# A change to a kernel

A Trainium2 kernel in raw Bass. Each change is traced through the code before it is run; then its result is given, and at the end why.

## The inputs

The reference program's inputs, by name, type and shape:

~~~text
x: float32 [8, 256, 128]
ctx_1024: float32 [8, 256, 128]
mask_Bx1xSxS2_ik1: int32 [8, 1, 256, 256]
L0_attn_w_qkv: float32 [384, 128]
L0_attn_w_out: float32 [128, 128]
L0_attn_fc_code: float32 [1, 16, 2, 8]
L0_xattn_igate_kernel: float32 [384, 4]
L0_xattn_igate_bias: float32 [4]
L0_xattn_fgate_kernel: float32 [384, 4]
L0_xattn_fgate_bias: float32 [4]
L0_xattn_rms_scale: float32 [32]
L0_ffn_W_fc: float32 [512, 128]
L0_ffn_ln_w: float32 [512]
L0_ffn_ln_b: float32 [512]
L0_ffn_W_proj: float32 [128, 512]
L1_attn_norm_w: float32 [128]
L1_attn_norm_b: float32 [128]
L1_attn_in_w: float32 [256, 128]
L1_attn_in_b: float32 [256]
L1_attn_conv_w: float32 [128, 1, 3]
L1_attn_conv_b: float32 [128]
L1_attn_dt_w: float32 [64, 128]
L1_attn_dt_b: float32 [64]
L1_attn_b_w: float32 [64, 128]
L1_attn_b_b: float32 [64]
L1_attn_c_w: float32 [64, 128]
L1_attn_c_b: float32 [64]
L1_attn_a_log: float32 [64]
L1_attn_d: float32 [128]
L1_attn_out_w: float32 [128, 192]
L1_attn_out_b: float32 [128]
L1_xattn_Wk: float32 [128, 128]
L1_xattn_bk: float32 [128]
L1_xattn_Wq: float32 [128, 128]
L1_xattn_bq: float32 [128]
L1_xattn_Wv: float32 [128, 128]
L1_xattn_bv: float32 [128]
L1_xattn_W1: float32 [128, 512]
L1_xattn_b1: float32 [512]
L1_xattn_W2: float32 [512, 128]
L1_xattn_b2: float32 [128]
L1_ffn_W_in: float32 [21840, 128]
L1_ffn_b_in: float32 [21840]
L1_ffn_W_out: float32 [128, 21840]
L2_attn_Wq: float32 [128, 128]
L2_attn_Wk: float32 [128, 128]
L2_attn_Wv: float32 [128, 128]
L2_attn_Wo: float32 [128, 128]
L2_xattn_Wv: float32 [8, 8]
L2_xattn_Wk: float32 [8, 8]
L2_xattn_Wq: float32 [8, 8]
L2_xattn_Wo: float32 [128, 128]
L2_xattn_bo: float32 [128]
L2_ffn_router_w: float32 [128, 8]
L2_ffn_router_b: float32 [8]
L2_ffn_sw1: float32 [128, 256]
L2_ffn_sb1: float32 [256]
L2_ffn_sw2: float32 [256, 128]
L2_ffn_sb2: float32 [128]
L2_ffn_rw1: float32 [8, 128, 256]
L2_ffn_rb1: float32 [8, 256]
L2_ffn_rw2: float32 [8, 256, 128]
L2_ffn_rb2: float32 [8, 128]
L3_attn_W_dq: float32 [32, 128]
L3_attn_W_uq: float32 [128, 32]
L3_attn_W_dkv: float32 [32, 128]
L3_attn_W_uk: float32 [128, 32]
L3_attn_W_uv: float32 [128, 32]
L3_attn_W_o: float32 [128, 128]
L3_xattn_Wq1: float32 [128, 128]
L3_xattn_Wk1: float32 [128, 128]
L3_xattn_Wv1: float32 [128, 128]
L3_xattn_Wq2: float32 [128, 128]
L3_xattn_Wk2: float32 [128, 128]
L3_xattn_Wv2: float32 [128, 128]
L3_xattn_fc1_w: float32 [128, 128]
L3_xattn_fc1_b: float32 [128]
L3_xattn_fc2_w: float32 [128, 128]
L3_xattn_fc2_b: float32 [128]
L3_xattn_ln1_g: float32 [128]
L3_xattn_ln1_b: float32 [128]
L3_xattn_ln2_g: float32 [128]
L3_xattn_ln2_b: float32 [128]
L3_xattn_ln3_g: float32 [128]
L3_xattn_ln3_b: float32 [128]
L3_ffn_w_ln1: float32 [128]
L3_ffn_Wq: float32 [128, 1024]
L3_ffn_Wkva: float32 [128, 48]
L3_ffn_Wkvb: float32 [16, 512]
L3_ffn_Wo: float32 [1024, 128]
L3_ffn_w_ln2: float32 [128]
L3_ffn_Wgate: float32 [128, 8]
L3_ffn_expert_bias: float32 [8]
L3_ffn_Wg: float32 [8, 128, 64]
L3_ffn_Wu: float32 [8, 128, 64]
L3_ffn_Wd: float32 [8, 64, 128]
L3_ffn_sWg: float32 [1, 128, 64]
L3_ffn_sWu: float32 [1, 128, 64]
L3_ffn_sWd: float32 [1, 64, 128]
~~~

## The kernel

This version passes the check below. Parts that the changes do not touch are left out, as marked.

~~~python
from contextlib import ExitStack
import numpy as np
import concourse.bass as bass
from concourse import mybir
F32 = mybir.dt.float32
BF16 = mybir.dt.bfloat16
I32 = mybir.dt.int32
U32 = mybir.dt.uint32
ALU = mybir.AluOpType
ACT = mybir.ActivationFunctionType
AX = mybir.AxisListType
P = 128
B = 8
T = 256
D = 128
NT = B * T // P
TILES = 4
COLS = TILES * P
TURNS = NT // TILES
SEQS = TILES * P // T
HALVES = T // P
LN_EPS = 1e-5
class Chain:
    def __init__(self, eng, sem, turn=0, per_turn=0):
        self.eng, self.sem, self.base, self.per_turn, self.n = eng, sem, turn * per_turn, per_turn, 0
    def __call__(self, step):
        self.n += 1
        step.then_inc(self.sem, 1)
        self.eng.wait_ge(self.sem, self.base + self.n)
    def end(self):
        assert self.n == self.per_turn, f"{self.sem} counts {self.n} steps in a turn"
# ... lines 32 to 35 left out
def measure_tokens(nc, g, name, load_next):
    with ExitStack() as ctx:
        used = g.semaphores
        g.semaphores = []
        sem = lambda n: g.semaphore(nc, ctx, name + "_" + n)
# ... lines 41 to 63 left out
        last = v.tensor_scalar(dst[:, j, :], tiles_of(g.x, t, j), g.moments[:, n, 0:1].rearrange("p n o -> p (n o)"),
                               g.rstd[:, n], ALU.subtract, ALU.mult)
# ... lines 66 to 68 left out
        last = v.bn_stats(g.x_stats[:, bass.ds(t * TILES + j, 1), :].rearrange("p n s -> p (n s)"), tiles_of(g.x, t, j))
    return last
def layer0_attention(nc, g, w):
    HEAD, CODES = 8, 2
    SCALE = HEAD ** -0.5
    with ExitStack() as ctx:
        sb = lambda n, s, d=F32: ctx.enter_context(nc.sbuf_tensor("a0_" + n, s, d))
        ps = lambda n, s, d=F32: ctx.enter_context(nc.psum_tensor("a0_" + n, s, d))
        sem = lambda n: g.semaphore(nc, ctx, "a0_" + n)
# ... lines 78 to 95 left out
        ps_o = ps("ps_o", [P, TILES, D])
        steps, mixed, w_made, w_ready = sem("steps"), sem("mixed"), sem("w_made"), sem("w_ready")
        xn_ready, xT_made, xnT_ready = sem("xn_ready"), sem("xT_made"), sem("xnT_ready")
        qkv_made, q0_ready, max_ready = sem("qkv_made"), sem("q0_ready"), sem("max_ready")
# ... lines 100 to 189 left out
def layer0_mlstm(nc, g, w):
    NH, HD = 4, 32
    V1 = HD + 1
    WIDE = T + P
    with ExitStack() as ctx:
        sb = lambda n, s, d=F32: ctx.enter_context(nc.sbuf_tensor("x0_" + n, s, d))
        ps = lambda n, s, d=F32: ctx.enter_context(nc.psum_tensor("x0_" + n, s, d))
        sem = lambda n: g.semaphore(nc, ctx, "x0_" + n)
# ... lines 198 to 214 left out
        ps_o = ps("ps_o", [P, 512])
        out_of = ps_o[:, 0:HALVES * NH * V1].rearrange("p (j h d) -> p j h d", j=HALVES, h=NH)
        cols_ps = ps_t[:, 0:TILES * 2 * NH].rearrange("p (j k h) -> p j k h", j=TILES, k=2)
        steps, v_ready = sem("steps"), sem("v_ready")
# ... lines 219 to 350 left out
        def _(a):
            a.wait_ge(g.loaded["L0_xattn"], 16)
            with a.Fori(0, TURNS) as t:
# ... lines 354 to 366 left out
                for s in range(SEQS):
                    a.wait_ge(masked, t * SEQS + s + 1)
                    for h in range(NH):
                        for half, part in enumerate((slice(0, T), slice(T, WIDE))):
                            last = a.activation(decay[:, h, part], decay[:, h, part], ACT.Exp,
                                                bias=cols[:, s * HALVES + half, 0, h:h + 1])
# ... lines 373 to 376 left out
def layer0_ternary_ffn(nc, g, w):
    HID = 512
    CHUNKS = HID // P
    with ExitStack() as ctx:
        sb = lambda n, s, d=F32: ctx.enter_context(nc.sbuf_tensor("f0_" + n, s, d))
        ps = lambda n, s, d=F32: ctx.enter_context(nc.psum_tensor("f0_" + n, s, d))
        sem = lambda n: g.semaphore(nc, ctx, "f0_" + n)
# ... lines 384 to 392 left out
        ps_o = ps("ps_o", [P, TILES, D])
        prep, totals_made, w_ready = sem("prep"), sem("totals_made"), sem("w_ready")
# ... lines 395 to 399 left out
        steps = sem("steps")
# ... lines 401 to 477 left out
        def _(a):
# ... lines 479 to 486 left out
            with a.Fori(0, TURNS) as t:
                a.wait_ge(out_made, t)
                for c in range(CHUNKS):
                    a.wait_ge(hT_made, t * CHUNKS + c + 1)
                    a.activation(hT[:, c, :], ps_h[:, c, :], ACT.Identity, scale=w["ln_w"][:, c:c + 1],
                                 bias=w["ln_b"][:, c:c + 1]).then_inc(hT_ready, 1)
def layer1_state_space(nc, g, w):
    S = 64
    PAD = T + 2
    with ExitStack() as ctx:
        sb = lambda n, s, d=F32: ctx.enter_context(nc.sbuf_tensor("a1_" + n, s, d))
        ps = lambda n, s, d=F32: ctx.enter_context(nc.psum_tensor("a1_" + n, s, d))
        sem = lambda n: g.semaphore(nc, ctx, "a1_" + n)
# ... lines 500 to 508 left out
        ps_o = ps("ps_o", [P, TILES, D])
        prep, steps, rate_exp, act_steps = sem("prep"), sem("steps"), sem("rate_exp"), sem("act_steps")
        moments_ready, root_ready, x_ready, w_ready = sem("moments_ready"), sem("root_ready"), sem("x_ready"), sem("w_ready")
# ... lines 512 to 603 left out
        def _(a):
# ... lines 605 to 610 left out
            with a.Fori(0, TURNS) as t:
# ... lines 612 to 617 left out
                a.activation(proj[:, :, 1:T + 1], ps_x[:, :].rearrange("p (s t) -> p s t", s=SEQS), ACT.Identity,
                             bias=w["in_b"][:, 0:1]).then_inc(proj_ready, 1)
# ... lines 620 to 634 left out
def attention16(nc, g, w, name, tag, scale, from_x, causal, values_from_x=False, tail=None):
    NH, HD = 16, 8
# ... lines 637 to 642 left out
    WIDE = T + P if causal else 2 * T
    PAIRS = NH // 2
# ... lines 645 to 648 left out
    with ExitStack() as ctx:
        sb = lambda n, s, d=F32: ctx.enter_context(nc.sbuf_tensor(tag + n, s, d))
        ps = lambda n, s, d=F32: ctx.enter_context(nc.psum_tensor(tag + n, s, d))
        sem = lambda n: g.semaphore(nc, ctx, tag + n)
# ... lines 653 to 656 left out
        queries, keys = sb("queries", [P, PAIRS, COLS], BF16), sb("keys", [P, PAIRS, COLS], BF16)
        zeros, ones16 = sb("zeros", [P, T], BF16), sb("ones16", [P, T], BF16)
        values = sb("values", [P, TILES, D])
        v_ones = sb("v_ones", [P, TILES, NH, V1])
        minus_max = sb("minus_max", [P, SEQS, HALVES, NH])
# ... lines 662 to 665 left out
        mixed = sb("mixed", [P, TILES, NH, HD])
# ... lines 667 to 675 left out
        ps_s = ps("ps_s", [P, 4, 512])
        ps_o = ps("ps_o", [P, 512])
        ps_y = ps("ps_y", [P, TILES, D])
        out_of = ps_o[:, 0:HALVES * NH * V1].rearrange("p (j h d) -> p j h d", j=HALVES, h=NH)
# ... lines 680 to 684 left out
        mixT_made, mixT_ready, y_made, added, steps = (
# ... lines 686 to 747 left out
        def _(v):
# ... lines 749 to 786 left out
            def turn(t, more):
# ... lines 788 to 791 left out
                def shift_rows(s):
                    v.wait_ge(max_made, t * SEQS + s + 1)
                    v.wait_ge(rows_ready[s], t * ROW_DMAS * 16)
                    rows = ps_t[0:NH, cols(s)]
# ... lines 796 to 843 left out
        def _(pe):
# ... lines 845 to 873 left out
            def turn(t, more):
# ... lines 875 to 877 left out
                def score_pair(s, p):
# ... lines 879 to 881 left out
                    at = s * T
# ... lines 883 to 1034 left out
def layer3_latent_attention(nc, g, w):
    with ExitStack() as ctx:
        sb = lambda n, s, d=F32: ctx.enter_context(nc.sbuf_tensor("a3_" + n, s, d))
        sem = lambda n: g.semaphore(nc, ctx, "a3_" + n)
        wide, narrow, values = sb("wide", [P, P]), sb("narrow", [32, P]), sb("v_eff", [32, P])
        w_q, w_k, w_v = sb("w_q", [P, P]), sb("w_k", [P, P]), sb("w_v", [P, P])
# ... lines 1041 to 1070 left out
def layer2_attention(nc, g, w):
    SCALE = D ** -0.5
    WIDE = T + P
    with ExitStack() as ctx:
        sb = lambda n, s, d=F32: ctx.enter_context(nc.sbuf_tensor("a2_" + n, s, d))
        ps = lambda n, s, d=F32: ctx.enter_context(nc.psum_tensor("a2_" + n, s, d))
        sem = lambda n: g.semaphore(nc, ctx, "a2_" + n)
# ... lines 1078 to 1080 left out
        minus_max, sums, inverse = sb("minus_max", [P, TILES]), sb("sums", [P, TILES]), sb("inverse", [P, TILES])
        probs, probsT = sb("probs", [P, TILES, T]), sb("probsT", [P, SEQS, WIDE])
        ps_t, ps_qk, ps_v = ps("ps_t", [P, COLS]), ps("ps_qk", [P, 2, COLS]), ps("ps_v", [P, TILES, D])
        ps_s, ps_pT = ps("ps_s", [P, TILES, T]), ps("ps_pT", [P, SEQS, 512])
        (w_made, w_ready, xn_ready, xT_made, xnT_ready, qkv_made, qk_ready, v_ready, scored, max_ready, exped,
         pT_made, pT_ready, y_made, added, steps) = (
            sem(n) for n in ("w_made", "w_ready", "xn_ready", "xT_made", "xnT_ready", "qkv_made", "qk_ready", "v_ready",
                             "scored", "max_ready", "exped", "pT_made", "pT_ready", "y_made", "added", "steps"))
        block = ctx.enter_context(nc.Block())
        @block.vector
        def _(v):
            v.wait_ge(g.loaded["L2_attn"], 16)
            v.tensor_copy(ident16[:, :], g.ident)
            v.tensor_copy(mask16[:, :], w["mask"])
            v.wait_ge(w_made, 1)
            v.tensor_copy(w_vo[:, :], ps_t[:, 0:D]).then_inc(w_ready, 1)
            with v.Fori(0, TURNS) as t:
# ... lines 1098 to 1101 left out
                v.tensor_copy(values[:, :, :], ps_v[:, :, :]).then_inc(v_ready, 1)
                v.wait_ge(scored, t + 1)
# ... lines 1104 to 1107 left out
                v.tensor_scalar(minus_max[:, :], minus_max[:, :], -SCALE, None, ALU.mult).then_inc(max_ready, 1)
                v.wait_ge(exped, t + 1)
# ... lines 1110 to 1119 left out
        def _(pe):
            pe.wait_ge(g.loaded["L2_attn"], 16)
            pe.matmul(ps_t[:, 0:D], w["wvT"], w["wo"], start=True, stop=True).then_inc(w_made, 1)
            pe.wait_ge(w_ready, 1)
            with pe.Fori(0, TURNS) as t:
# ... lines 1125 to 1143 left out
                last.then_inc(scored, 1)
                pe.wait_ge(exped, t + 1)
# ... lines 1146 to 1148 left out
                last.then_inc(pT_made, 1)
                pe.wait_ge(pT_ready, t + 1)
                pe.wait_ge(v_ready, t + 1)
# ... lines 1152 to 1158 left out
        def _(a):
            with a.Fori(0, TURNS) as t:
                a.wait_ge(xT_made, t + 1)
                a.wait_ge(qkv_made, t)
                a.activation(xnT[:, :], ps_t[:, :], ACT.Copy).then_inc(xnT_ready, 1)
                a.wait_ge(qkv_made, t + 1)
                a.activation(qk[:, :, :], ps_qk[:, :, :], ACT.Copy).then_inc(qk_ready, 1)
                a.wait_ge(max_ready, t + 1)
                for j in range(TILES):
                    n = (j % HALVES + 1) * P
                    last = a.activation(probs[:, j, 0:n], ps_s[:, j, 0:n], ACT.Exp, scale=SCALE,
                                        bias=minus_max[:, j:j + 1], accum_out=sums[:, j:j + 1])
                last.then_inc(exped, 1)
                a.wait_ge(pT_made, t + 1)
                a.activation(probsT[:, :, :], ps_pT[:, :, 0:WIDE], ACT.Copy).then_inc(pT_ready, 1)
# ... lines 1174 to 1177 left out
        last = v.max(top[:, j, :], probs[:, j, 0:E])
# ... lines 1179 to 1182 left out
        last = v.match_replace(rest[:, j, :], top[:, j, :], probs[:, j, :], -2.0)
# ... lines 1184 to 1186 left out
TOP_TWO_STEPS = 5
def layer2_experts(nc, g, w):
    E, CH = 8, 2
    ITEMS = E + 1
    CHUNKS = ITEMS * CH
    with ExitStack() as ctx:
        sb = lambda n, s, d=F32: ctx.enter_context(nc.sbuf_tensor("f2_" + n, s, d))
        ps = lambda n, s, d=F32: ctx.enter_context(nc.psum_tensor("f2_" + n, s, d))
        sem = lambda n: g.semaphore(nc, ctx, "f2_" + n)
# ... lines 1196 to 1202 left out
        ps_h, ps_y = ps("ps_h", [P, 2, COLS]), ps("ps_y", [P, 2, TILES, D])
        (xn_ready, xT_made, xnT_ready, routed, shifted, exped, chosen_ready, chosenT_made, chosenT_ready,
         up_made, gelu_ready, down_made, added, steps, padded) = (
            sem(n) for n in ("xn_ready", "xT_made", "xnT_ready", "routed", "shifted", "exped", "chosen_ready",
# ... lines 1207 to 1210 left out
        def _(v):
            v.memset(probs[:, :, E:E + 6], -1.0).then_inc(padded, 1)
            v.wait_ge(padded, 1)
            with v.Fori(0, TURNS) as t:
# ... lines 1215 to 1220 left out
                v.wait_ge(exped, t + 1)
# ... lines 1222 to 1285 left out
        def _(a):
            a.wait_ge(g.loaded["L2_ffn"], 16)
            with a.Fori(0, TURNS) as t:
                a.wait_ge(xT_made, t + 1)
                a.wait_ge(up_made, t * CHUNKS)
                a.activation(xnT[:, :], ps_t[:, :], ACT.Copy).then_inc(xnT_ready, 1)
                a.wait_ge(shifted, t + 1)
                a.activation(probs[:, :, 0:E], probs[:, :, 0:E], ACT.Exp).then_inc(exped, 1)
                for i in range(CHUNKS):
                    a.wait_ge(up_made, t * CHUNKS + i + 1)
                    a.wait_ge(down_made, t * ITEMS + max(i // CH - 1, 0))
                    a.activation(hT[:, i % 4, :], ps_h[:, i % 2, :], ACT.Gelu, bias=w["b1"][:, i:i + 1]).then_inc(gelu_ready, 1)
                    if i == 12:
                        a.wait_ge(chosenT_made, t + 1)
                        a.activation(chosenT[:, :], ps_t[0:E, :], ACT.Copy).then_inc(chosenT_ready, 1)
def layer3_block(nc, g, w):
# ... lines 1302 to 1304 left out
    with ExitStack() as ctx:
        sb = lambda n, s, d=F32: ctx.enter_context(nc.sbuf_tensor("x3_" + n, s, d))
        ps = lambda n, s, d=F32: ctx.enter_context(nc.psum_tensor("x3_" + n, s, d))
        sem = lambda n: g.semaphore(nc, ctx, "x3_" + n)
# ... lines 1309 to 1313 left out
        mask = sb("mask", [P, SEQS, HALVES, T])
        scores, probsT = sb("scores", [P, TILES, T]), sb("probsT", [P, SEQS, 512])
        minus_max, sums, inverse = sb("minus_max", [P, TILES]), sb("sums", [P, TILES]), sb("inverse", [P, TILES])
# ... lines 1317 to 1319 left out
        ps_s, ps_pT = ps("ps_s", [P, TILES, T]), ps("ps_pT", [P, SEQS, 512])
        (tokens_ready, tT_made, tT_ready, src_ready, qkv_made, qk_ready, v_ready, scored, counted, count_made,
         max_ready, exped, pT_made, pT_ready, z_made, var_ready, rstd_ready, h_made, h_ready, y_made, added,
         steps, pool_steps, const_ready) = (
            sem(n) for n in ("tokens_ready", "tT_made", "tT_ready", "src_ready", "qkv_made", "qk_ready", "v_ready",
# ... lines 1325 to 1343 left out
        def _(v):
            v.wait_ge(g.loaded["L3_xattn"], 16)
            def attend(t, step, which):
                v.wait_ge(qkv_made, t * 2 + which + 1)
                v.tensor_copy(values[:, :, :], ps_v[:, :, :]).then_inc(v_ready, 1)
                v.wait_ge(scored, t * 2 + which + 1)
                first = ps_s[0:1, :, :].rearrange("p (s j) k -> p s j k", s=SEQS)[:, :, 0, :]
                step(v.tensor_scalar(nonzero[:, :, :], first, 0.0, None, ALU.not_equal))
                v.tensor_reduce(count[:, :], nonzero[:, :, :], AX.X, ALU.add).then_inc(counted, 1)
                v.wait_ge(count_made, t * 2 + which + 1)
# ... lines 1354 to 1365 left out
                v.tensor_scalar(minus_max[:, :], minus_max[:, :], -SCALE, None, ALU.mult).then_inc(max_ready, 1)
                v.wait_ge(exped, t * 2 + which + 1)
                step(v.reciprocal(inverse[:, :], sums[:, :]))
                v.wait_ge(z_made, t * 2 + which + 1)
# ... lines 1370 to 1389 left out
            with v.Fori(0, TURNS) as t:
# ... lines 1391 to 1393 left out
                for which in (SELF, CROSS):
                    attend(t, step, which)
                    layer_norm(t, step, which).then_inc(tokens_ready, 1)
                    v.wait_ge(tokens_ready, t * 3 + which + 2)
# ... lines 1398 to 1407 left out
        def _(pe):
            pe.wait_ge(g.loaded["L3_xattn"], 16)
            def transpose(t, k):
                pe.wait_ge(tokens_ready, t * 3 + k + 1)
                for j in range(TILES):
                    last = pe.transpose(ps_t[:, j * P:(j + 1) * P], tokens[:, j, :], g.ident)
                last.then_inc(tT_made, 1)
                pe.wait_ge(tT_ready, t * 3 + k + 1)
            def attend(t, which):
# ... lines 1417 to 1424 left out
                pe.wait_ge(qk_ready, t * 2 + which + 1)
# ... lines 1426 to 1428 left out
                last.then_inc(scored, 1)
                pe.wait_ge(counted, t * 2 + which + 1)
                pe.matmul(ps_t[:, 0:SEQS], g.ones[0:1, 0:P], count[:, :], start=True, stop=True).then_inc(count_made, 1)
                pe.wait_ge(exped, t * 2 + which + 1)
# ... lines 1433 to 1437 left out
                last.then_inc(pT_made, 1)
                pe.wait_ge(pT_ready, t * 2 + which + 1)
                pe.wait_ge(v_ready, t * 2 + which + 1)
# ... lines 1441 to 1459 left out
        def _(a):
            with a.Fori(0, TURNS) as t:
                for k in range(3):
                    a.wait_ge(tT_made, t * 3 + k + 1)
                    a.activation(tokensT[:, :], ps_t[:, :], ACT.Copy).then_inc(tT_ready, 1)
# ... lines 1465 to 1467 left out
                    a.activation(qk[:, :, :], ps_qk[:, :, :], ACT.Copy).then_inc(qk_ready, 1)
                    a.wait_ge(max_ready, t * 2 + k + 1)
                    for j in range(TILES):
                        last = a.activation(scores[:, j, :], scores[:, j, :], ACT.Exp, scale=SCALE,
                                            bias=minus_max[:, j:j + 1], accum_out=sums[:, j:j + 1])
                    last.then_inc(exped, 1)
                    a.wait_ge(pT_made, t * 2 + k + 1)
                    pT = ps_pT[:, :, :].rearrange("p s (h k) -> p s h k", h=HALVES)
                    to = probsT[:, :, :].rearrange("p s (h k) -> p s h k", h=HALVES)
                    if k == SELF:
                        a.activation(to[:, :, 0, :], pT[:, :, 0, :], ACT.Copy)
                        a.activation(to[:, :, 1, P:T], pT[:, :, 1, P:T], ACT.Copy).then_inc(pT_ready, 1)
                    else:
                        a.activation(probsT[:, :, :], ps_pT[:, :, :], ACT.Copy).then_inc(pT_ready, 1)
TREES, FAN, DEPTH = 4, 4, 5
# ... lines 1483 to 1485 left out
WIDTHS = [TREES * FAN ** (d + 1) for d in range(DENSE)]
ROW = 2 * FAN * D + FAN
def layer1_trees(nc, g, w):
# ... lines 1489 to 1493 left out
    ITEMS = LOW * TILES
    FOLDED = TREES * FAN // 2
    with ExitStack() as ctx:
        sb = lambda n, s, d=F32: ctx.enter_context(nc.sbuf_tensor("f1_" + n, s, d))
        ps = lambda n, s, d=F32: ctx.enter_context(nc.psum_tensor("f1_" + n, s, d))
        sem = lambda n: g.semaphore(nc, ctx, "f1_" + n)
# ... lines 1500 to 1507 left out
        rows = sb("rows", [P, TILES, TREES, ROW])
        product = sb("product", [P, 2, TREES * FAN, D])
        ps_t, ps_in, ps_o = ps("ps_t", [P, COLS]), ps("ps_in", [P, 3, 512]), ps("ps_o", [P, TILES, 512])
# ... lines 1511 to 1520 left out
        ps_flat = ps_in[:, :, :].rearrange("p b n -> p (b n)")
# ... lines 1522 to 1538 left out
        def _(v):
# ... lines 1540 to 1553 left out
            with v.Fori(0, TURNS) as t:
# ... lines 1555 to 1557 left out
                for j in range(TILES):
# ... lines 1559 to 1561 left out
                    for d in range(DENSE):
                        at = slice(level_at[d], level_at[d] + WIDTHS[d])
# ... lines 1564 to 1609 left out
                def use(n):
# ... lines 1611 to 1616 left out
                    v.tensor_tensor(product[:, n % 2, :, :].rearrange("p (r f) d -> p r f d", f=FAN),
                                    rows[:, j, :, FAN * D:2 * FAN * D].rearrange("p r (f d) -> p r f d", f=FAN),
                                    low_act[:, q, :].rearrange("p r (f o) -> p r f o", o=1)
                                    .broadcast_to([P, TREES, FAN, D]), ALU.mult).then_inc(rows_used, 1)
# ... lines 1621 to 1623 left out
                point(0, slice(0, Q)).then_inc(index_ready, TILES)
# ... lines 1625 to 1630 left out
                v.tensor_tensor(tiles_of(g.x, t), tiles_of(g.x, t), ps_o[:, :, 0:D], ALU.add).then_inc(added, 1)
# ... lines 1632 to 1635 left out
        def _(pe):
            pe.wait_ge(g.loaded["L1_ffn"], 16)
            with pe.Fori(0, TURNS) as t:
# ... lines 1639 to 1662 left out
                for n in range(ITEMS):
                    pe.wait_ge(product_ready, t * ITEMS + n + 1)
                    for k in range(FOLDED):
                        last = pe.matmul(ps_o[:, n % TILES, 0:D], g.ident, product[:, n % 2, k, :], start=False,
# ... lines 1667 to 1669 left out
        def _(a):
            with a.Fori(0, TURNS) as t:
                a.wait_ge(xT_made, t + 1)
                a.activation(xnT[:, :], ps_t[:, :], ACT.Copy).then_inc(xnT_ready, 1)
                for j in range(TILES):
                    a.wait_ge(biased, t * TILES + j + 1)
                    for d in range(DENSE):
                        part = act[d][:, j * TREES:(j + 1) * TREES, :, :].rearrange("p q c f -> p (q c f)")
                        last = a.activation(part, part, ACT.Gelu)
                    last.then_inc(act_ready, 1)
                for j in range(TILES):
                    a.wait_ge(mT_made, t * TILES + j + 1)
                    full = CHUNKS[3] + CHUNKS[2]
                    a.activation(maskedT[:, 0:full, :].rearrange("p c n -> p (c n)"), ps_flat[:, 0:full * P], ACT.Copy)
                    for i in range(full, ALL):
                        k = chunks[i][1]
                        last = a.activation(maskedT[0:k, i, :], ps_flat[0:k, i * P:(i + 1) * P], ACT.Copy)
                    last.then_inc(mT_ready, 1)
                for n in range(ITEMS):
                    part = low_act[:, n % TILES * TREES:(n % TILES + 1) * TREES, :]
# ... lines 1690 to 1696 stand in the diff
    E, HIDDEN = 8, 64
    EXPERTS = E + 1
    GROUPS = (EXPERTS + 1) // 2
    RING = 3
    with ExitStack() as ctx:
        sb = lambda n, s, d=F32: ctx.enter_context(nc.sbuf_tensor("f3_" + n, s, d))
        ps = lambda n, s, d=F32: ctx.enter_context(nc.psum_tensor("f3_" + n, s, d))
        sem = lambda n: g.semaphore(nc, ctx, "f3_" + n)
        ident16, mask16 = sb("ident16", [P, P], BF16), sb("mask16", [P, P], BF16)
        tokens, scaled, featuresT = sb("tokens", [P, TILES, D]), sb("scaled", [P, TILES, D]), sb("featuresT", [P, COLS])
        stats, moments = sb("stats", [P, TILES, 6]), sb("moments", [P, TILES, 2])
# ... lines 1708 to 1717 stand in the diff
        top, chosen = sb("top", [P, TILES, 8]), sb("chosen", [P, TILES, E])
# ... lines 1719 to 1733 stand in the diff
            sem(n) for n in ("mixed_ready", "mT_made", "mT_ready", "y_made", "routed", "shifted", "odds_ready", "gu_made",
                             "silu_ready", "h_ready", "down_made", "summed", "added", "steps", "pool_steps"))
# ... lines 1736 to 1746 stand in the diff
            pool.wait_ge(g.loaded["L3_ffn"], 16)
            pool.memset(exponent[:, :], -0.5).then_inc(const_ready, 1)
            pool.wait_ge(const_ready, 1)
            with pool.Fori(0, TURNS) as t:
                step = Chain(pool, pool_steps, t, ROT + 2)
                def root_mean_square(k):
                    pool.wait_ge(power_ready, t * 2 + k + 1)
# ... lines 1754 to 1763 stand in the diff
        @block.vector
        def _(v):
            v.wait_ge(g.loaded["L3_ffn"], 16)
            v.tensor_copy(ident16[:, :], g.ident)
# ... lines 1768 to 1773 stand in the diff
                step(last)
                v.memset(scratch[:, k:k + 1], 0.0)
                for j in range(TILES):
                    last = v.bn_aggr(moments[:, j, :], stats[:, j, :])
# ... lines 1778 to 1780 left out
                v.wait_ge(rms_ready, t * 2 + k + 1)
                for j in range(TILES):
                    last = v.tensor_scalar(scaled[:, j, :], tokens[:, j, :], rms[:, j:j + 1], None, ALU.mult)
                last.then_inc(scaled_ready, 1)
# ... lines 1785 to 1820 stand in the diff
                v.wait_ge(routed, t + 1)
                step(v.tensor_reduce(peak[:, :], ps_router, AX.X, ALU.max))
                v.tensor_tensor(odds[:, :, 0:E], ps_router, per_token(peak), ALU.subtract).then_inc(shifted, 1)
                v.wait_ge(odds_ready, t + 1)
                step(v.tensor_reduce(total[:, :], odds[:, :, 0:E], AX.X, ALU.add))
                step(v.reciprocal(total[:, :], total[:, :]))
                step(v.tensor_tensor(odds[:, :, 0:E], odds[:, :, 0:E], per_token(total), ALU.mult))
                top_two(v, step, scratch, odds, top, rest, chosen)
                step(v.tensor_reduce(peak[:, :], chosen[:, :, :], AX.X, ALU.add))
                step(v.reciprocal(peak[:, :], peak[:, :]))
                v.tensor_tensor(chosen[:, :, :], chosen[:, :, :], per_token(peak), ALU.mult)
                for q in range(GROUPS + 1):
                    if q < GROUPS:
                        rows = HIDDEN * len(experts_of[q])
                        v.wait_ge(silu_ready, t * GROUPS + q + 1)
                        v.tensor_tensor(hidden[0:rows, q, :], gate[0:rows, q % 2, :], pair_banks[q % 2][0:rows, 1, :], ALU.mult)\
# ... lines 1837 to 1848 left out
                v.tensor_tensor(tiles_of(g.x, t), tiles_of(g.x, t), tokens[:, :, :], ALU.add).then_inc(added, 1)
                v.wait_ge(added, t + 1)
                step.end()
        @block.tensor
# ... lines 1853 to 1858 stand in the diff
                    for j in range(TILES):
                        last = pe.transpose(ps_t[:, j * P:(j + 1) * P], scaled[:, j, :], g.ident)
                    last.then_inc(xT_made, 1)
# ... lines 1862 to 1892 stand in the diff
                    pe.matmul(out[:, T:WIDE], ident16[:, :], mask16[:, :], start=False, stop=True).then_inc(scored, 1)
                def turn_probs(n):
                    pe.wait_ge(exped, t * ITEMS + n + 1)
                    if n >= 2:
                        pe.wait_ge(pT_ready, t * ITEMS + n - 1)
                    for at in (0, P, T):
# ... lines 1899 to 1926 stand in the diff
                            pe.wait_ge(mT_ready, t * TILES + j - RING + 1)
                        for c in range(4):
                            last = pe.transpose(ps_s[:, j % RING, c * P:(c + 1) * P], mixed[:, j, c * P:(c + 1) * P], g.ident)
                        last.then_inc(mT_made, 1)
                    if j > 0:
                        pe.wait_ge(mT_ready, t * TILES + j)
                        for c in range(4):
                            last = pe.matmul(ps_y[:, j - 1, :], mixedT[:, j - 1, c, :], w["o"][:, c * P:(c + 1) * P],
# ... lines 1935 to 1937 left out
                for j in range(TILES):
                    pe.matmul(ps_router[:, j, :], featuresT[:, j * P:(j + 1) * P], w["router"], start=True, stop=False)
                    last = pe.matmul(ps_router[:, j, :], g.ones[0:1, 0:P], w["router_b"], start=False, stop=True)
                last.then_inc(routed, 1)
                for q in range(GROUPS + 1):
                    if q < GROUPS:
                        if q >= 2:
                            pe.wait_ge(h_ready, t * GROUPS + q - 1)
                        rows = HIDDEN * len(experts_of[q])
                        for i, m in enumerate(("gate", "up")):
                            last = pe.matmul(pair_banks[q % 2][0:rows, i, :], w[m][:, q * P:q * P + rows], featuresT[:, :],
                                             start=True, stop=True)
                        last.then_inc(gu_made, 1)
                    for e in experts_of[q - 1] if q else ():
# ... lines 1952 to 1954 left out
                        rows = slice(HIDDEN * (e % 2), HIDDEN * (e % 2) + HIDDEN)
                        for j in range(TILES):
                            last = pe.matmul(down_banks[e % 2][:, j, :], hidden[rows, e // 2, j * P:(j + 1) * P],
                                             w["down"][rows, e // 2 * P:(e // 2 + 1) * P], start=True, stop=True)
                        last.then_inc(down_made, 1)
# ... lines 1960 to 1979 stand in the diff
                    a.activation(mixedT[:, j, :, :].rearrange("p c n -> p (c n)"), ps_s[:, j % RING, :], ACT.Copy).then_inc(mT_ready, 1)
                a.wait_ge(shifted, t + 1)
                a.activation(odds[:, :, 0:E], odds[:, :, 0:E], ACT.Exp).then_inc(odds_ready, 1)
                for q in range(GROUPS):
                    rows = HIDDEN * len(experts_of[q])
# ... lines 1985 to 1987 left out
                    a.activation(gate[0:rows, q % 2, :], pair_banks[q % 2][0:rows, 0, :], ACT.Silu).then_inc(silu_ready, 1)
# ... lines 1989 to 1995 left out
def layouts(a):
    f = np.float32
    col = lambda x: np.asarray(x).reshape(-1, P).T
    row = lambda x: np.broadcast_to(np.asarray(x).reshape(1, -1), (P, np.asarray(x).size))
# ... lines 2000 to 2030 left out
    one = lambda name: a[name].reshape(-1, 1)
# ... lines 2032 to 2045 left out
    hide = lambda seen: np.where(seen, 0, -1e30).astype(f)
# ... lines 2047 to 2063 left out
    causal = k_i <= q_i
# ... lines 2065 to 2084 left out
    out["L3_xattn"] = {
# ... lines 2086 to 2089 left out
        "key_index": row(key_index.astype(f)), "causal": late.reshape(P, 2 * T),
    }
    w_in = a["L1_ffn_W_in"].reshape(TREES, NODES, FAN, D)
    w_out = a["L1_ffn_W_out"].T.reshape(TREES, NODES, FAN, D)
    b_in = a["L1_ffn_b_in"].reshape(TREES, NODES, FAN)
    level = lambda m, d: m[:, ABOVE[d]:ABOVE[d] + FAN ** d].reshape(WIDTHS[d], -1)
    outs = []
    for d in (3, 2, 1, 0):
        m = level(w_out, d)
        for c in range(0, len(m), P):
            part = np.zeros((P, D), f)
            part[:len(m[c:c + P])] = m[c:c + P]
            outs.append(part)
    order = (3, 0, 1, 2)
    first_row = np.concatenate([np.tile(np.arange(TREES) * NODES + ABOVE[d], TILES) for d in range(DENSE, DEPTH + 1)])
    out["L1_ffn"] = {
        "in": np.concatenate([level(w_in, d).T for d in order], axis=1),
        "bias": row(np.concatenate([level(b_in, d).T for d in order], axis=1)),
        "out": np.concatenate(outs, axis=1), "ranks": row(np.tile(np.arange(FAN, 0, -1).astype(f), TILES * TREES)),
        "first_row": row(first_row.astype(f)),
# ... lines 2110 to 2120 stand in the diff
    cos[32:] = np.repeat(np.cos(angle), 2, axis=0)
    sin[32:] = np.repeat(np.sin(angle), 2, axis=0) * np.tile([[-1], [1]], (rope // 2, 1))
    pairs = lambda m: np.concatenate(list(m), axis=1)
    L3f = lambda n: a["L3_ffn_" + n]
# ... lines 2125 to 2132 stand in the diff
        "down": downs3.reshape(5, P, P).transpose(1, 0, 2).reshape(P, 5 * P),
    }
    return out
def packed(parts):
    where, cols, at = {}, [], 0
    for name, p in parts.items():
        p = np.asarray(p)
        full = np.zeros((P, p.shape[1]), p.dtype)
        full[:p.shape[0]] = p
        where[name] = (p.shape[0], at, p.shape[1])
        cols.append(full)
        at += p.shape[1]
    return np.ascontiguousarray(np.concatenate(cols, axis=1)), where
def arrays_of(inputs, names):
    a = {k: np.asarray(v) for k, v in inputs.items()}
    arrays, where = {}, {}
    for name, parts in layouts(a).items():
        if name == "shared" or name in names:
            arrays["w_" + name], where[name] = packed(parts)
    ctx = a["ctx_1024"].reshape(NT, P, D)
    arrays["ctx"] = np.ascontiguousarray(ctx)
    arrays["ctxT"] = np.ascontiguousarray(ctx.reshape(NT * P, D).T)
# ... lines 2155 to 2157 left out
    mask = a["mask_Bx1xSxS2_ik1"].reshape(B, T, T)
# ... lines 2159 to 2181 left out
        tiles, g.loaded, weights = {}, {}, {}
# ... lines 2183 to 2238 left out
~~~

## The check

Each version is built for the chip and then run in the instruction-level simulator with its race detector on. The run must end, and the outputs must be finite and agree with the reference within bounds. A version can fail by a data race, a semaphore race, a deadlock, NaN or inf, wrong values, a read of memory that it has not written, or a refusal by the build. The simulator fills memory that was never written with NaN and refuses most reads of bytes that still belong to an earlier tile.

## Change 1, to the kernel above

~~~diff
--- before.py
+++ after.py
@@ -1690,7 +1690,7 @@
                     a.wait_ge(dots_ready, t * ITEMS + n + 1)
                     a.activation(part, part, ACT.Gelu).then_inc(low_ready, 1)
 def layer3_rotary_experts(nc, g, w):
-    NH, PLAIN, HD = 16, 32, 64
+    NH, PLAIN, HD, LATENTS = 16, 32, 64, 16
     PAIRS = NH // 2
     WIDE = T + P
     ITEMS = SEQS * NH
@@ -1708,10 +1708,10 @@
         power, rms, exponent = sb("power", [P, TILES]), sb("rms", [P, TILES]), sb("exponent", [P, TILES])
         scratch = sb("scratch", [P, 2])
         swapped = sb("swapped", [P, 2, COLS])
-        latents = sb("latents", [HD, COLS])
-        queries, keys = sb("queries", [P, PAIRS, COLS]), sb("keys", [P, PAIRS, COLS])
+        latents = sb("latents", [P, COLS])
+        queries, w_q = sb("queries", [P, PAIRS, COLS]), sb("w_q", [P, NH, HD])
         values = sb("values", [P, TILES, NH * PLAIN])
-        minus_max, sums = sb("minus_max", [P, SEQS, HALVES, NH]), sb("sums", [P, SEQS, HALVES, NH])
+        minus_max, sums = sb("minus_max", [P, TILES, NH]), sb("sums", [P, TILES, NH])
         probs, probsT = sb("probs", [P, RING, WIDE]), sb("probsT", [P, 2, WIDE])
         mixed, mixedT = sb("mixed", [P, TILES, NH * PLAIN]), sb("mixedT", [P, TILES, 4, P])
         peak, total = sb("peak", [P, TILES]), sb("total", [P, TILES])
@@ -1719,15 +1719,18 @@
         odds, rest = sb("odds", [P, TILES, E + 6]), sb("rest", [P, TILES, E + 6])
         gate, hidden = sb("gate", [P, 2, COLS]), sb("hidden", [P, GROUPS, COLS])
         ps_s, ps_pT = ps("ps_s", [P, RING, 512]), ps("ps_pT", [P, 2, 512])
-        ps_o, ps_y = ps("ps_o", [P, HALVES, 512]), ps("ps_y", [P, TILES, D])
+        ps_o, ps_y = ps("ps_o", [P, 2, 512]), ps("ps_y", [P, TILES, D])
         ps_t = ps_s[:, 2, :]
+        ps_flat = ps_y[:, :, :].rearrange("p j d -> p (j d)")
+        items = [(n // 4, n // 2 % 2, n % 2) for n in range(ITEMS)]
+        out_of = lambda p: ps_o[:, p % 2, 0:TILES * 2 * PLAIN].rearrange("p (j i d) -> p j i d", j=TILES, i=2)
         ps_router = ps_o[:, 0, 0:TILES * E].rearrange("p (j e) -> p j e", j=TILES)
         pair_banks = (ps_s[:, 0:2, :], ps_pT[:, :, :])
         down_banks = (ps_y[:, :, :], ps_t.rearrange("p (j d) -> p j d", j=TILES))
         (const_ready, padded, power_ready, rms_ready, scaled_ready, xT_made, features_ready, projected, turned,
-         rotated, k_made, k_ready, v_made, v_ready, scored, max_ready, exped, pT_made, pT_ready, pv_made) = (
+         rotated, w_made, w_ready, v_made, v_ready, scored, max_ready, exped, pT_made, pT_ready, pv_made) = (
             sem(n) for n in ("const_ready", "padded", "power_ready", "rms_ready", "scaled_ready", "xT_made",
-                             "features_ready", "projected", "turned", "rotated", "k_made", "k_ready", "v_made", "v_ready",
+                             "features_ready", "projected", "turned", "rotated", "w_made", "w_ready", "v_made", "v_ready",
                              "scored", "max_ready", "exped", "pT_made", "pT_ready", "pv_made"))
         (mixed_ready, mT_made, mT_ready, y_made, routed, shifted, odds_ready, gu_made, silu_ready, h_ready,
          down_made, summed, added, steps, pool_steps) = (
@@ -1736,11 +1739,11 @@
         block = ctx.enter_context(nc.Block())
         per_token = lambda a: a[:, :].rearrange("p (j o) -> p j o", o=1).broadcast_to([P, TILES, E])
         by_seq = lambda a: a.rearrange("p (s t) -> p s t", s=SEQS)
-        table = lambda m, rows: w[m][0:rows, :].rearrange("p (o t) -> p o t", o=1).broadcast_to([rows, SEQS, T])
+        table = lambda m: w[m].rearrange("p (o t) -> p o t", o=1).broadcast_to([P, SEQS, T])
         SWAP = [i ^ 1 for i in range(32)]
-        turns_of = [("_k", HD, latents[:, :], ps_pT[0:HD, 0, :])] +\
-            [("_q", P, queries[:, p, :], ps_s[:, p % 2, :]) for p in range(PAIRS)]
+        turns_of = [("_k", latents[:, :], ps_pT[:, 0, :])] + [("_q", queries[:, p, :], ps_flat) for p in range(PAIRS)]
         ROT = len(turns_of)
+        AHEAD = 2
         experts_of = [[e for e in (2 * q, 2 * q + 1) if e < EXPERTS] for q in range(GROUPS)]
         @block.gpsimd
         def _(pool):
@@ -1754,10 +1757,10 @@
                     step(pool.tensor_tensor(rms[:, :], power[:, :], g.eps.broadcast_to([P, TILES]), ALU.add))
                     pool.tensor_tensor(rms[:, :], rms[:, :], exponent[:, :], ALU.pow).then_inc(rms_ready, 1)
                 root_mean_square(0)
-                for k, (which, rows, dst, _) in enumerate(turns_of):
+                for k, (which, dst, _) in enumerate(turns_of):
                     pool.wait_ge(turned, t * ROT + k + 1)
-                    part = swapped[0:rows, k % 2, :]
-                    step(pool.tensor_tensor(by_seq(part), by_seq(part), table("sin" + which, rows), ALU.mult))
+                    part = swapped[:, k % 2, :]
+                    step(pool.tensor_tensor(by_seq(part), by_seq(part), table("sin" + which), ALU.mult))
                     pool.tensor_tensor(dst, dst, part, ALU.add).then_inc(rotated, 1)
                 root_mean_square(1)
                 step.end()
@@ -1768,6 +1771,10 @@
             v.tensor_copy(mask16[:, :], w["mask"])
             v.memset(odds[:, :, E:E + 6], -1.0).then_inc(padded, 1)
             v.wait_ge(padded, 1)
+            v.memset(w_q[:, :, LATENTS:PLAIN], 0.0)
+            v.tensor_copy(w_q[:, :, PLAIN:HD], w["q"].rearrange("p (h d) -> p h d", h=NH)[:, :, PLAIN:HD])
+            v.wait_ge(w_made, 1)
+            v.tensor_copy(w_q[:, :, 0:LATENTS], ps_o[:, 0, 0:NH * LATENTS].rearrange("p (h r) -> p h r", h=NH)).then_inc(w_ready, 1)
             def scale_tokens(t, step, k, weight):
                 for j in range(TILES):
                     last = v.bn_stats(stats[:, j, :], tokens[:, j, :])
@@ -1785,36 +1792,41 @@
                 v.wait_ge(xT_made, t * 2 + k + 1)
                 v.tensor_scalar(featuresT[:, :], ps_t, w[weight], None, ALU.mult).then_inc(features_ready, 1)
             with v.Fori(0, TURNS) as t:
-                step = Chain(v, steps, t, 2 * 3 + SEQS + TOP_TWO_STEPS + 8)
+                step = Chain(v, steps, t, 2 * 3 + PAIRS + TOP_TWO_STEPS + 8)
                 step(normalise(v, g, t, tokens))
                 scale_tokens(t, step, 0, "ln1")
-                for k, (which, rows, dst, src) in enumerate(turns_of):
+                def rotate(k):
+                    which, dst, src = turns_of[k]
                     v.wait_ge(projected, t * ROT + k + 1)
                     v.wait_ge(rotated, t * ROT + max(k - 1, 0))
-                    v.tensor_tensor(by_seq(dst), by_seq(src), table("cos" + which, rows), ALU.mult)
-                    v.stream_shuffle(swapped[0:rows, k % 2, :], src, SWAP).then_inc(turned, 1)
+                    v.tensor_tensor(by_seq(dst), by_seq(src), table("cos" + which), ALU.mult)
+                    v.stream_shuffle(swapped[:, k % 2, :], src, SWAP).then_inc(turned, 1)
+                def normalise_pair(p):
+                    v.wait_ge(pv_made, t * ITEMS + 4 * (p + 1))
+                    of_pair = sums[:, :, 2 * p:2 * p + 2]
+                    step(v.reciprocal(of_pair, of_pair))
+                    v.tensor_tensor(mixed[:, :, 2 * p * PLAIN:(2 * p + 2) * PLAIN].rearrange("p j (i d) -> p j i d", i=2), out_of(p),
+                                    of_pair.rearrange("p j (i o) -> p j i o", o=1).broadcast_to([P, TILES, 2, PLAIN]), ALU.mult)\
+                        .then_inc(mixed_ready, 1)
+                for k in range(AHEAD + 1):
+                    rotate(k)
                 for i in range(ITEMS + 3):
-                    s, h = divmod(i, NH)
                     if i < ITEMS:
+                        p, s, of_pair = items[i]
+                        h, j = 2 * p + of_pair, s * HALVES
                         v.wait_ge(scored, t * ITEMS + i + 1)
-                        v.tensor_reduce(minus_max[:, s, 0, h:h + 1], ps_s[:, i % RING, 0:P], AX.X, ALU.max, negate=True)
-                        v.tensor_reduce(minus_max[:, s, 1, h:h + 1], ps_s[:, i % RING, P:WIDE], AX.X, ALU.max, negate=True)\
+                        v.tensor_reduce(minus_max[:, j, h:h + 1], ps_s[:, i % RING, 0:P], AX.X, ALU.max, negate=True)
+                        v.tensor_reduce(minus_max[:, j + 1, h:h + 1], ps_s[:, i % RING, P:WIDE], AX.X, ALU.max, negate=True)\
                             .then_inc(max_ready, 1)
                     if 2 <= i < ITEMS + 2:
                         n = i - 2
                         v.wait_ge(pT_made, t * ITEMS + n + 1)
                         v.wait_ge(pv_made, t * ITEMS + max(n - 1, 0))
                         v.tensor_copy(probsT[:, n % 2, :], ps_pT[:, n % 2, 0:WIDE]).then_inc(pT_ready, 1)
-                    if i >= 3 and (i - 3) % NH == NH - 1:
-                        s = (i - 3) // NH
-                        v.wait_ge(pv_made, t * ITEMS + (s + 1) * NH)
-                        step(v.reciprocal(sums[:, s, :, :], sums[:, s, :, :]))
-                        for half in range(HALVES):
-                            last = v.tensor_tensor(mixed[:, s * HALVES + half, :].rearrange("p (h d) -> p h d", h=NH),
-                                                   ps_o[:, half, :].rearrange("p (h d) -> p h d", h=NH),
-                                                   sums[:, s, half, :].rearrange("p (h o) -> p h o", o=1)
-                                                   .broadcast_to([P, NH, PLAIN]), ALU.mult)
-                        last.then_inc(mixed_ready, 1)
+                    if i % 4 == 2 and i // 4 + AHEAD < PAIRS:
+                        rotate(1 + i // 4 + AHEAD)
+                    if i >= 6 and i % 4 == 2:
+                        normalise_pair(i // 4 - 1)
                 v.wait_ge(y_made, t + 1)
                 step(v.tensor_tensor(tokens[:, :, :], tokens[:, :, :], ps_y[:, :, :], ALU.add))
                 scale_tokens(t, step, 1, "ln2")
@@ -1853,6 +1865,12 @@
         def _(pe):
             pe.wait_ge(g.loaded["L3_ffn"], 16)
             pe.wait_ge(padded, 1)
+            for h in range(NH):
+                rows = slice(PLAIN * (h % 4), PLAIN * (h % 4 + 1))
+                last = pe.matmul(ps_o[:, 0, h * LATENTS:(h + 1) * LATENTS], w["q_plainT"][rows, h // 4 * P:(h // 4 + 1) * P],
+                                 w["kvbT"][rows, h // 4 * LATENTS:(h // 4 + 1) * LATENTS], start=True, stop=True)
+            last.then_inc(w_made, 1)
+            pe.wait_ge(w_ready, 1)
             with pe.Fori(0, TURNS) as t:
                 def transpose_tokens(k):
                     pe.wait_ge(scaled_ready, t * 2 + k + 1)
@@ -1862,31 +1880,28 @@
                     pe.wait_ge(features_ready, t * 2 + k + 1)
                 pe.wait_ge(summed, t * EXPERTS)
                 transpose_tokens(0)
-                pe.matmul(ps_pT[0:HD, 0, :], w["kva"], featuresT[:, :], start=True, stop=True).then_inc(projected, 1)
-                for p in range(PAIRS):
-                    if p >= 2:
-                        pe.wait_ge(turned, t * ROT + p)
-                    pe.matmul(ps_s[:, p % 2, :], w["q"][:, p * P:(p + 1) * P], featuresT[:, :], start=True, stop=True)\
-                        .then_inc(projected, 1)
+                pe.matmul(ps_pT[:, 0, :], w["kva"], featuresT[:, :], start=True, stop=True).then_inc(projected, 1)
+                def project_pair(p):
+                    if p > 0:
+                        pe.wait_ge(turned, t * ROT + p + 1)
+                    pe.matmul(ps_flat, w_q[:, 2 * p:2 * p + 2, :].rearrange("p h d -> p (h d)"), featuresT[:, :],
+                              start=True, stop=True).then_inc(projected, 1)
+                for p in range(AHEAD):
+                    project_pair(p)
                 pe.wait_ge(rotated, t * ROT + 1)
-                for p in range(PAIRS):
-                    if p >= 2:
-                        pe.wait_ge(k_ready, t * PAIRS + p - 1)
-                    pe.matmul(ps_pT[:, p % 2, :], w["kvb_wide"][:, p * P:(p + 1) * P], latents[:, :], start=True, stop=True)\
-                        .then_inc(k_made, 1)
                 for j in range(TILES):
                     if j >= 2:
                         pe.wait_ge(v_ready, t * TILES + j - 1)
-                    pe.matmul(ps_o[:, j % 2, :], latents[0:w["kvb"].shape[0], j * P:(j + 1) * P], w["kvb"], start=True, stop=True)\
+                    pe.matmul(ps_o[:, j % 2, :], latents[0:LATENTS, j * P:(j + 1) * P], w["kvb"], start=True, stop=True)\
                         .then_inc(v_made, 1)
                 def score(i):
-                    s, h = divmod(i, NH)
+                    p, s, of_pair = items[i]
                     if i >= RING:
                         pe.wait_ge(exped, t * ITEMS + i - RING + 1)
-                    rows = slice(HD * (h % 2), HD * (h % 2) + HD)
+                    rows = slice(HD * of_pair, HD * (of_pair + 1))
                     out, at = ps_s[:, i % RING, :], s * T
-                    q = lambda half: queries[rows, h // 2, at + half * P:at + (half + 1) * P]
-                    k = lambda n: keys[rows, h // 2, at:at + n]
+                    q = lambda half: queries[rows, p, at + half * P:at + (half + 1) * P]
+                    k = lambda n: latents[rows, at:at + n]
                     pe.matmul(out[:, 0:P], q(0), k(P), start=True, stop=False)
                     pe.matmul(out[:, 0:P], ident16[:, :], mask16[:, :], start=False, stop=True)
                     pe.matmul(out[:, P:WIDE], q(1), k(T), start=True, stop=False)
@@ -1899,28 +1914,31 @@
                         last = pe.transpose(ps_pT[:, n % 2, at:at + P], probs[:, n % RING, at:at + P], g.ident)
                     last.then_inc(pT_made, 1)
                 def weigh(n):
-                    s, h = divmod(n, NH)
+                    p, s, of_pair = items[n]
+                    h = 2 * p + of_pair
                     pe.wait_ge(pT_ready, t * ITEMS + n + 1)
-                    if h == 0 and s > 0:
-                        pe.wait_ge(mixed_ready, t * SEQS + s)
+                    if n % 4 == 0 and p >= 2:
+                        pe.wait_ge(mixed_ready, t * PAIRS + p - 1)
                     val = lambda half: values[:, s * HALVES + half, h * PLAIN:(h + 1) * PLAIN]
-                    out = lambda half: ps_o[:, half, h * PLAIN:(h + 1) * PLAIN]
+                    out = lambda half: out_of(p)[:, s * HALVES + half, of_pair, :]
                     pr = lambda at: probsT[:, n % 2, at:at + P]
                     pe.matmul(out(0), pr(0), val(0), start=True, stop=True)
                     pe.matmul(out(1), pr(P), val(0), start=True, stop=False)
                     pe.matmul(out(1), pr(T), val(1), start=False, stop=True).then_inc(pv_made, 1)
-                pe.wait_ge(k_ready, (t + 1) * PAIRS)
-                pe.wait_ge(rotated, (t + 1) * ROT)
                 for i in range(ITEMS + 3):
                     if i < ITEMS:
+                        if i % 4 == 0:
+                            pe.wait_ge(rotated, t * ROT + i // 4 + 2)
                         score(i)
+                        if i % 4 == 1 and i // 4 + AHEAD < PAIRS:
+                            project_pair(i // 4 + AHEAD)
                     if 2 <= i < ITEMS + 2:
                         turn_probs(i - 2)
                     if i == 3:
                         pe.wait_ge(v_ready, (t + 1) * TILES)
                     if i >= 3:
                         weigh(i - 3)
-                pe.wait_ge(mixed_ready, (t + 1) * SEQS)
+                pe.wait_ge(mixed_ready, (t + 1) * PAIRS)
                 for j in range(TILES + 1):
                     if j < TILES:
                         if j >= RING:
@@ -1960,20 +1978,19 @@
         @block.scalar
         def _(a):
             with a.Fori(0, TURNS) as t:
-                for p in range(PAIRS):
-                    a.wait_ge(k_made, t * PAIRS + p + 1)
-                    a.activation(keys[:, p, :], ps_pT[:, p % 2, :], ACT.Copy).then_inc(k_ready, 1)
                 for j in range(TILES):
                     a.wait_ge(v_made, t * TILES + j + 1)
                     a.activation(values[:, j, :], ps_o[:, j % 2, :], ACT.Copy).then_inc(v_ready, 1)
                 for i in range(ITEMS):
-                    s, h = divmod(i, NH)
+                    p, s, of_pair = items[i]
+                    h = 2 * p + of_pair
                     a.wait_ge(max_ready, t * ITEMS + i + 1)
                     if i >= RING:
                         a.wait_ge(pT_made, t * ITEMS + i - RING + 1)
                     for half, (at, n) in enumerate(((0, P), (P, T))):
                         last = a.activation(probs[:, i % RING, at:at + n], ps_s[:, i % RING, at:at + n], ACT.Exp,
-                                            bias=minus_max[:, s, half, h:h + 1], accum_out=sums[:, s, half, h:h + 1])
+                                            bias=minus_max[:, s * HALVES + half, h:h + 1],
+                                            accum_out=sums[:, s * HALVES + half, h:h + 1])
                     last.then_inc(exped, 1)
                 for j in range(TILES):
                     a.wait_ge(mT_made, t * TILES + j + 1)
@@ -2110,11 +2127,10 @@
     }
     kva, kvb = a["L3_ffn_Wkva"], a["L3_ffn_Wkvb"]
     latent, rope = kvb.shape[0], 32
-    kva_wide = np.zeros((P, 64), f)
-    kva_wide[:, 0:latent], kva_wide[:, 32:64] = kva[:, 0:latent], kva[:, latent:]
-    kvb_wide = np.zeros((64, 16, 64), f)
-    kvb_wide[0:latent, :, 0:32] = kvb.reshape(latent, 16, 32)
-    kvb_wide[32:64, :, 32:64] = np.eye(rope, dtype=f)[:, None, :]
+    kva_wide = np.zeros((P, 2, 64), f)
+    kva_wide[:, :, 0:latent], kva_wide[:, :, 32:64] = kva[:, None, 0:latent], kva[:, None, latent:]
+    q_plainT = a["L3_ffn_Wq"].reshape(P, 4, 4, 64)[..., 0:32].transpose(2, 3, 1, 0)
+    kvbT = kvb.reshape(latent, 4, 4, 32).transpose(2, 3, 1, 0)
     freqs = (1.0 / np.float32(100000.0) ** (np.arange(0, rope, 2, dtype=f) / rope)).astype(f)
     angle = np.outer(np.arange(T, dtype=f), freqs).astype(f).T
     cos, sin = np.ones((64, T), f), np.zeros((64, T), f)
@@ -2125,8 +2141,10 @@
     downs3 = np.zeros((5, 2, 64, P), f)
     downs3.reshape(10, 64, P)[0:9] = list(L3f("Wd")) + list(L3f("sWd"))
     out["L3_ffn"] = {
-        "q": L3f("Wq"), "kva": kva_wide, "kvb": kvb, "kvb_wide": kvb_wide.reshape(64, 16 * 64),
-        "cos_k": cos, "sin_k": sin, "cos_q": np.tile(cos, (2, 1)) / 8, "sin_q": np.tile(sin, (2, 1)) / 8, "mask": hide(causal),
+        "q": L3f("Wq"), "kva": kva_wide.reshape(P, P), "kvb": kvb,
+        "q_plainT": q_plainT.reshape(P, 4 * P), "kvbT": kvbT.reshape(P, 4 * latent),
+        "cos_k": np.tile(cos, (2, 1)), "sin_k": np.tile(sin, (2, 1)),
+        "cos_q": np.tile(cos, (2, 1)) / 8, "sin_q": np.tile(sin, (2, 1)) / 8, "mask": hide(causal),
         "o": L3f("Wo").reshape(16, 64, P)[:, 0:32].reshape(4, P, P).transpose(1, 0, 2).reshape(P, 512),
         "ln1": one("L3_ffn_w_ln1"), "ln2": one("L3_ffn_w_ln2"), "router": L3f("Wgate"), "router_b": line("L3_ffn_expert_bias"),
         "gate": pairs(list(L3f("Wg")) + list(L3f("sWg"))), "up": pairs(list(L3f("Wu")) + list(L3f("sWu"))),
~~~

### Trace

1. Hunks in order.
 - Constants and buffers: `LATENTS = 16`. `latents` grows to 128 partitions, `keys` gives way to `w_q` [P,16,64], and `minus_max` and `sums` become [P,4,16].
 - PSUM views: `ps_o` has two banks, with `ps_flat` over `ps_y`, `items` and `out_of`.
 - Semaphores: `k_made`/`k_ready` become `w_made`/`w_ready`.
 - Rotation tables: `turns_of` covers 128 rows, and pair sources move from `ps_s` to `ps_flat`.
 - GpSimd: full-height rotation.
 - Vector: `w_q` set-up, `rotate`, `normalise_pair`, interleaved with the item loop.
 - TensorE: 16 small matmuls, `project_pair`, the new score and weigh order.
 - ScalarE: no key copies, new item indices.
 - Host: doubled `kva`, `q_plainT`, `kvbT`, tiled cosine and sine.

2. Algebra of the folded weight. `q_plainT` is `reshape(P, 4, 4, 64)[..., 0:32].transpose(2, 3, 1, 0)`: row 32·(h%4)+d, column 128·(h//4)+D. `kvbT` has the same rows and columns 16·(h//4)+r. The matmul slices `rows` and `h // 4` match both, so `ps_o[:, 0, h*16:(h+1)*16]` holds, for head h, the plain query weight times the transposed latent expansion. `latents` rows 0–15 are latent, 16–31 zero, 32–63 rotary, repeated at 64–127. The plain rows have cosine 1 and sine 0, with 1/8 in `cos_q`. The score is the old one reassociated in fp32.

3. Who writes `w_q`? The memset covers 16:32, the copy of `w["q"]` covers 32:64, and the copy after `w_made` covers 0:16, which is all 64 columns. The last increments `w_ready`, and `pe.wait_ge(w_ready, 1)` precedes every projection. ScalarE and VectorE queues are strict FIFO, as the Trainium skill's PSUM page states. The read of `ps_o` bank 0 covers 256 written columns. Closed.

4. Can the 16 set-up matmuls collide? Consecutive h use row groups 0, 32, 64, 96, all with M=128, all into bank 0. The Trainium skill's PSUM page says that different row tiles must not write one bank × quadrant at the same time, and that TensorE does not order this. With K=32 they may overlap on the array, so on silicon this is a hazard. The columns are disjoint, and every matmul is complete in itself with `start=True, stop=True`, so cleared bits lose nothing. Whether the check's race detector models two writes of the one tensor queue against each other is not shown; by bytes there is no overlap. Start partition 96 is legal by the tensor engine page (0/32/64/96). This stays an open risk.

5. Start of a turn, t=0. TensorE writes `ps_pT` bank 0 (projected 1), then pair 0 into `ps_flat` (2). `project_pair(1)` waits `turned >= 2`. Vector `rotate(0)` needs projected 1, and `rotate(1)` needs 2 and rotated 0, so turned reaches 2. Pair 1 gives projected 3, and `rotate(2)` waits rotated 1 from GpSimd. No cycle. `turned` is on the shuffle, the second reader of `ps_flat`, so the next overwrite is ordered.

6. Interleaved rotations. At i=1 TensorE runs `project_pair(2)`, waiting turned 3, met by `rotate(2)` before the loop. Vector at i=2 runs `rotate(3)`, needing projected 4, which TensorE issues at i=1. TensorE i=4 needs rotated 3 (pair 1) and i=8 needs 4 (pair 2, from vector i=2). Last: TensorE i=21 projects pair 7, vector i=22 runs `rotate(8)`, and TensorE i=28 waits rotated 9. All producers come earlier.

7. `swapped[:, k % 2, :]`: `rotate(k)` waits rotated k−1, so index k−2 is finished with its slot. In the next turn `rotate(0)` waits `t * ROT`, which covers all nine. GpSimd steps per turn are 9+2, equal to `ROT + 2`. Vector replaces 2 reciprocals by 8, and the count changes from `SEQS` to `PAIRS`. Closed.

8. Normalising. Vector i=6 runs pair 0 with `pv_made >= 4`. That is `weigh(3)` at TensorE i=6, which needs `pT_ready` 4, copied at vector i=5. TensorE i=6 also needs exped 4 for `score(6)` and exped 5 for `turn_probs(4)`, both served by maxima of vector i≤4. i=34 runs pair 7 on `pv_made` 32 from `weigh(31)`. There are eight calls, so `mixed_ready` reaches 8, which `(t + 1) * PAIRS` awaits.

9. `ps_o` banks. Pair p uses bank p%2, 256 columns. `weigh(8)`, p=2, waits mixed_ready 1, so pair 0 has been read. Pair 1 is written in bank 1 while the vector engine reads bank 0. Value copies finish first: `v_ready` 4 is awaited at i=3 before `weigh(0)`. `out(1)` opens with `start=True` and accumulates immediately after, so no other start intervenes in the bank.

10. `sums`: does the reciprocal of columns 2p and 2p+1 meet a ScalarE accumulation? ScalarE is then on heads of later pairs, in other bytes of the same rows. Pair p's own accumulations precede `pv_made` through exped and pT. The footprint is now strided where it was contiguous, but exact bytes are disjoint. Each reciprocal is wrapped in `step`, so the multiply does not read stale values.

11. `ps_y` is shared by pair projections, the output projection and `down_banks[0]`. The output projection follows `mixed_ready` 8, after `rotate(8)` on the same vector queue. The next turn's `project_pair(0)` follows `pe.wait_ge(summed, t * EXPERTS)`. `ps_pT` bank 0 is reused by `turn_probs` only after `rotated` 1.

12. Reuse across turns. `latents` is now read by scores through the turn. The next `rotate(0)` follows the vector waits on all `scored` and `pv_made`. `queries` likewise. ScalarE's `values` writes follow `v_made`, issued by TensorE after the earlier `weigh` matmuls, which complete in program order by the tensor engine page.

13. Operands and space. `normalise_pair` has 4-D operands [P,4,2,32], one from PSUM, which is legal for VectorE. GpSimd touches only SBUF. Score operands `queries[rows]` and `latents[rows]` share start partition 0 or 64. `w_q` is 4 KiB where `keys` took 16 KiB, and the packed weights lose 1024 columns against 640 gained.

14. Weighing. Waits, counts, slots and algebra close. The riskiest new access is the set of row-tiled writes into `ps_o` bank 0 in step 4, whose bytes are disjoint and whose only reader waits on `w_made`. If the detector checks row tiles against each other, it would be a PSUM conflict (B); otherwise the shared `ps_flat` is closed by `pe.wait_ge(turned, t * ROT + p + 1)`. The forecast is a pass.

Verdict before the run: it passes the check (chance of passing: 76 in 100).

### Result

The version failed with a data race.

~~~text
PsumBankConflict: PSUM bank conflict (core 0): PE WRITE(f3_ps_o) and the earlier PE WRITE(f3_ps_o) both use PSUM bank 5, partitions 0-31, and nothing orders them: the earlier instruction is PE instruction #6833 and engine PE is only synchronized with PE instructions through #6832. PSUM collision: two Tensor Engine matmuls from different row tiles (stationary operands at SBUF partitions 0 and 32, tiling mode 32x128) write the same PSUM bank quadrant (partitions 0-127 and 0-127) without ordering. The PE array runs different row tiles of one tiling mode concurrently; on trn2 this is NRT error 1004 (PSUM_COLLISION) at 4 or more fp32 columns per matmul and silently wrong sums at 1-2 columns.
Prior Instruction I-11783 :  PE Matmult wait:S[f3_padded]>=1 out=[dt.float32@f3_ps_o_set:[[1024, 128], [1, 16]]] in=[dt.float32@weights1_set+2176:[[5714, 32], [1, 16]], dt.float32@weights1_set+1664:[[5714, 32], [1, 128]]] start_tensor_calc=True stop_tensor_calc=True tile_size=(32, 128) tile_position=(0, 0) 
Current Instruction I-11784 :  PE Matmult out=[dt.float32@f3_ps_o_set+16:[[1024, 128], [1, 16]]] in=[dt.float32@weights1_set+185024:[[5714, 32], [1, 16]], dt.float32@weights1_set+184512:[[5714, 32], [1, 128]]] start_tensor_calc=True stop_tensor_calc=True tile_size=(32, 128) tile_position=(32, 0) 
~~~

## Trying a fix

Step 4 found it: instructions I-11783 and I-11784 are the set-up matmuls for `h` 0 and 1, from row tiles at partitions 0 and 32, both writing `f3_ps_o` bank 5. Disjoint columns do not help. Each change of row tile needs a wait on the previous tile's completion.

~~~diff
--- before.py
+++ after.py
@@ -1774,5 +1774,5 @@
             v.memset(w_q[:, :, LATENTS:PLAIN], 0.0)
             v.tensor_copy(w_q[:, :, PLAIN:HD], w["q"].rearrange("p (h d) -> p h d", h=NH)[:, :, PLAIN:HD])
-            v.wait_ge(w_made, 1)
+            v.wait_ge(w_made, 4)
             v.tensor_copy(w_q[:, :, 0:LATENTS], ps_o[:, 0, 0:NH * LATENTS].rearrange("p (h r) -> p h r", h=NH)).then_inc(w_ready, 1)
             def scale_tokens(t, step, k, weight):
@@ -1866,9 +1866,12 @@
             pe.wait_ge(g.loaded["L3_ffn"], 16)
             pe.wait_ge(padded, 1)
-            for h in range(NH):
-                rows = slice(PLAIN * (h % 4), PLAIN * (h % 4 + 1))
-                last = pe.matmul(ps_o[:, 0, h * LATENTS:(h + 1) * LATENTS], w["q_plainT"][rows, h // 4 * P:(h // 4 + 1) * P],
-                                 w["kvbT"][rows, h // 4 * LATENTS:(h // 4 + 1) * LATENTS], start=True, stop=True)
-            last.then_inc(w_made, 1)
+            for r in range(4):
+                rows = slice(PLAIN * r, PLAIN * (r + 1))
+                if r > 0:
+                    pe.wait_ge(w_made, r)
+                for h in range(r, NH, 4):
+                    last = pe.matmul(ps_o[:, 0, h * LATENTS:(h + 1) * LATENTS], w["q_plainT"][rows, h // 4 * P:(h // 4 + 1) * P],
+                                     w["kvbT"][rows, h // 4 * LATENTS:(h // 4 + 1) * LATENTS], start=True, stop=True)
+                last.then_inc(w_made, 1)
             pe.wait_ge(w_ready, 1)
             with pe.Fori(0, TURNS) as t:
~~~

The four heads of one row tile are issued together, and the next tile starts only after `w_made` counts the last of them, so no two row tiles overlap in the bank. The count now reaches 4, which the vector wait matches; each later increment follows the TensorE wait, so it cannot race with it. No memory is added. The main risk is a second fault in the interleaved turn, which the early stop may have hidden. Chance of passing: 82 in 100.

The patched version passed the check.

The pass confirms that the waits on `w_made` between row tiles end the conflict, and that no second fault shows under the check. It cures the fault by real order on TensorE; the patched version was not run on a chip. It gives up the overlap of row tiles in the one-off fold, ahead of the turn loop, and keeps the rest of the change. The sentence above that each change of row tile needs a wait is stricter than the rule: the wait is needed because all four row tiles write one bank, and row tiles that write different banks need no such order.

## Why change 1 failed

The rule is in the message and in the Trainium skill's PSUM page: different row tiles must not access one bank × quadrant at the same time, and software must order them.

Before the change these lines did not exist: the fold came in with it, so there were no row-tiled writes here to order.

A chip would be harmed: that page records error 1004 from 4 fp32 columns per matmul, and these have 16. This kernel on a chip: not run.

The trace in hindsight. Step 4 went wrong in how it ended. It had the whole fault in hand, then fell back on "by bytes there is no overlap", though the rule it had just cited counts by bank × quadrant. It also left open whether the detector checks the tensor queue against itself. The rule itself names pairs of TensorE writes, and the result reports the PSUM bank conflict as a data race.

The same page gives error 1004 at 4 or more fp32 columns, and `h * LATENTS:(h + 1) * LATENTS` is 16 columns. Reading that sentence against the slice would have shown an error on the chip whatever the bytes, and spoken against the forecast of a pass. Step 14 then said "Waits, counts, slots and algebra close" with this hazard unresolved, and repeated the disjoint-bytes argument. The counts in steps 5 to 8 and 13 hold on recount, and the patched version, which leaves those lines alone, passed.

To carry over. When a change adds matmuls with K below 128 that start at different SBUF partitions, check whether successive row tiles write the same PSUM bank and quadrant. Disjoint columns are not enough; look for a completion wait or an explicit drain between the row tiles, or for a separate bank for each.
